# A change to a kernel

A Trainium2 kernel in Tile. Each change is traced through the code before it is run; then its result is given, and at the end why.

## The inputs

The reference program's inputs, by name, type and shape:

~~~text
x: float32 [64, 256, 256]
adj: float32 [64, 256, 256]
L0_gnn_theta: float32 [256, 256]
L0_gnn_W_h: float32 [256, 256]
L0_gnn_W_t: float32 [256, 256]
L0_gnn_b_t: float32 [256]
L0_ffn_W_ih: float32 [1024, 256]
L0_ffn_W_hh: float32 [1024, 256]
L0_ffn_b_ih: float32 [1024]
L0_ffn_b_hh: float32 [1024]
L0_ffn_W_lin: float32 [2, 256]
L0_ffn_b_lin: float32 [2]
L0_ffn_fw_att: float32 [1, 256]
L0_ffn_bw_att: float32 [1, 256]
L1_gnn_W: float32 [256, 256]
L1_gnn_b: float32 [256]
L1_ffn_Wt: float32 [1024, 256]
L1_ffn_bt: float32 [1024]
L1_ffn_sl_cvx: float32 [1024, 8]
L1_ffn_of_cvx: float32 [1024, 8]
L1_ffn_sl_ccv: float32 [1024, 8]
L1_ffn_of_ccv: float32 [1024, 8]
L1_ffn_alpha: float32 [1024]
L1_ffn_Wc: float32 [256, 1024]
L1_ffn_bc: float32 [1024]
L1_ffn_Wg: float32 [256, 1024]
L1_ffn_bg: float32 [1024]
L1_ffn_Wd: float32 [1024, 256]
L1_ffn_bd: float32 [256]
~~~

## The kernel

This version passes the check below. Parts that the changes do not touch are left out, as marked.

~~~python
import math
from contextlib import ExitStack
import concourse.bass as bass
import concourse.tile as tile
from concourse import mybir
from concourse.masks import make_identity
from concourse._compat import with_exitstack
F32 = mybir.dt.float32
F32R = mybir.dt.float32r
BF16 = mybir.dt.bfloat16
I16 = mybir.dt.int16
I32 = mybir.dt.int32
# ... lines 13 to 16 left out
PSUM = bass.MemoryType.PSUM
DRAM = bass.MemoryType.DRAM
P = 128
# ... lines 20 to 30 left out
RANKS = [rank for rank, count in RANK_COUNTS for _ in range(count)]
# ... lines 32 to 34 left out
HINGES = HRANKS[0]
BIG = 1e30
TINY = 1e-12
class Plan:
    class Op:
        def __init__(self, engine, cost, run, needs, at, takes, gives, moved):
# ... lines 41 to 43 left out
            self.ready, self.after, self.behind = 0.0, [], []
            for op in needs:
                op.after.append(self)
    def __init__(self, bufs, far, landing):
        self.bufs, self.far, self.landing = bufs, far, landing
        self.ops, self.last = [], {}
    def add(self, engine, cost, run, needs=(), at=0.0, takes=(), gives=(), moved=0.0, line=None):
        op = self.Op(engine, cost, run, needs, at, takes, gives, moved)
        if line is not None:
            if line in self.last:
                self.last[line].behind.append(op)
# ... lines 55 to 57 left out
        self.ops.append(op)
        return op
    def in_order(self):
        held, slots, until, freed = {}, {}, {}, {}
# ... lines 62 to 64 left out
        waiting = {op.engine: [] for op in self.ops}
        free = dict.fromkeys(waiting, 0.0)
        for op in self.ops:
            if op.left == 0:
                waiting[op.engine].append(op)
# ... lines 70 to 79 left out
        for _ in range(len(self.ops)):
            best = None
            for ops in waiting.values():
                for op in ops:
                    start = start_of(op)
                    if start is not None:
                        key = (start, op.at, op.nth)
                        if best is None or key < best[0]:
                            best = key, op
            (start, _, _), op = best
# ... lines 90 to 94 left out
            for key in op.takes:
                slots[key[0]].append(key)
# ... lines 97 to 104 left out
            for then in op.after + op.behind:
                then.left -= 1
                if then.left == 0:
                    waiting[then.engine].append(then)
            yield op
@with_exitstack
def kernel_body(ctx: ExitStack, tc: tile.TileContext, a: dict, out: bass.AP):
    nc = tc.nc
    B, N, D = a["x"].shape
    H = D
    K = D // P
    NC = N // P
    FF = a["Wt"].shape[0]
    NF = FF // P
    NP = a["sl_cvx"].shape[1]
    NG = 4 * H // P
    assert K == 2 and NC == 2
    const = ctx.enter_context(tc.tile_pool(name="const", bufs=1))
    dram = ctx.enter_context(tc.tile_pool(name="dram", bufs=1, space=DRAM))
    ident = const.tile([P, P], F32, name="ident")
    make_identity(nc, ident)
    ident_b = const.tile([P, P], BF16, name="ident_b")
    nc.vector.tensor_copy(ident_b, ident)
# ... lines 128 to 131 left out
    ones = const.tile([P, N], F32, name="ones")
# ... lines 133 to 135 left out
    BPB = min(8, B)
    NBLK = B // BPB
    TOK = BPB * N
    NT = B * NC
# ... lines 140 to 143 left out
    dis = const.tile([P, NT], F32, name="dis")
    NPR = 4 + 3 * HINGES
    odd = const.tile([P, NF], F32, name="odd")
    prm = const.tile([P, NF, NPR], F32, name="prm")
    num_f = const.tile([P, P], F32, name="num_f")
    with tc.tile_pool(name="num", bufs=1) as pool:
# ... lines 150 to 162 left out
    x1_d = dram.tile([B, N, D], F32, name="x1_d")
# ... lines 164 to 167 left out
    wT_d = dram.tile([D, FF], F32, name="wT_d")
    x2_d = dram.tile([B, N, D], F32, name="x2_d")
    tot_d = dram.tile([B, D], F32, name="tot_d")
    def token_rows(t):
        return t.rearrange("(c p) d -> p c d", p=P)
    def pay_rows(b, of=pay_d):
        blk, n0 = divmod(b * N, NB * P)
        return token_rows(of[blk][n0 : n0 + N, :])
# ... lines 176 to 194 left out
    def transposed(psum, x, b):
        pt = psum.tile([P, 2, 2 * P], F32, name=f"pt_{b}", tag="pt")
        for i in range(2):
            for j in range(2):
                nc.tensor.transpose(
                    pt[:, j, i * P : (i + 1) * P], x[:, i, j * P : (j + 1) * P], ident
                )
        return pt
    ew_d = dram.tile([P, NF, D + 1], BF16, name="ew_d")
    ewT_d = dram.tile([P, K, FF], BF16, name="ewT_d")
    unit_d = dram.tile([FF, 4 * D + NPR], F32, name="unit_d")
    wc_d = dram.tile([D, FF], F32, name="wc_d")
    wg_d = dram.tile([D, FF], F32, name="wg_d")
    wd_d = dram.tile([FF, D], F32, name="wd_d")
    keep_ctx = ExitStack()
    kp = keep_ctx.enter_context(tc.tile_pool(name="kp", bufs=1))
    w_max = kp.tile([P, NF], F32, name="w_max")
    w_min = kp.tile([P, NF], F32, name="w_min")
    def room_of(pool, ranks):
        bins = ranks[0] + 1
        room = pool.tile([P, bins], F32, name=f"room_{bins}")
        for i, n in enumerate(range(bins - 1, -1, -1)):
            nc.gpsimd.memset(room[:, i : i + 1], float(sum(r > n for r in ranks) * P))
        return room
    def sort(sp, psum, need, room, over, tag):
# ... lines 220 to 236 left out
        for j in cols:
            pt = psum.tile([P, 512], F32, name=f"pt_{tag}_{j.start}", tag="pc")
            pt = pt[:, : j.stop - j.start]
            nc.tensor.matmul(pt, ones_b, hot_c[:, j], start=True, stop=True)
            nc.vector.tensor_copy(tot_c[:, j], pt)
# ... lines 242 to 248 left out
        for j in cols:
            pt = psum.tile([P, 512], F32, name=f"pw_{tag}_{j.start}", tag="pc")
            pt = pt[:, : j.stop - j.start]
            nc.tensor.matmul(pt, earlier, hot_c[:, j], start=True, stop=True)
            nc.vector.tensor_tensor(pos_c[:, j], pos_c[:, j], pt, ALU.add)
        nc.vector.tensor_tensor(pos, pos, hot, ALU.mult)
        at = sp.tile([P, nb], F32, name=f"at_{tag}", tag="at")
# ... lines 256 to 264 left out
        pp = psum.tile([P, 2, nb], F32, name=f"pp_{tag}", tag="pc")
        ch = min(nb, 16)
        for i0 in range(0, nb, ch):
            some = slice(i0, i0 + ch)
            rhot = sp.tile([P, ch, P], BF16, name=f"rhot_{tag}_{i0}", tag=f"rhot{i0 // ch % 2}")
            nc.vector.tensor_tensor(
                rhot,
                row[:, some].unsqueeze(2).to_broadcast([P, ch, P]),
# ... lines 273 to 275 left out
            thot = sp.tile([P, ch, 2, nb], BF16, name=f"thot_{tag}_{i0}", tag=f"thot{i0 // ch % 2}")
            nc.vector.tensor_tensor(
                thot[:, :, 0, :],
                til[:, some].unsqueeze(2).to_broadcast([P, ch, nb]),
# ... lines 280 to 282 left out
            nc.vector.tensor_tensor(
                thot[:, :, 1, :],
                thot[:, :, 0, :],
                num_f[:, some].unsqueeze(2).to_broadcast([P, ch, nb]),
# ... lines 287 to 305 left out
    with tc.tile_pool(name="b0", bufs=1) as wp, tc.tile_pool(name="psb", bufs=1, space=PSUM) as psb:
        bias = wp.tile([6, 4 * P], F32, name="bias")
        part = wp.tile([6, 4 * P], F32, name="part")
        cols = wp.tile([P, 2, NG], F32, name="cols")
        for i, n in enumerate(("b_ih", "b_hh")):
# ... lines 311 to 315 left out
        for g in range(4):
            nc.tensor.transpose(
                pb[:, g * P : (g + 1) * P],
                thrice[:, 2 * g : 2 * g + 2, :].rearrange("p j i -> p (j i)"),
                ident,
# ... lines 321 to 327 left out
        def thirds(rows_b, b, part, nth):
            for i in range(3):
                nc.vector.tensor_copy(rows_b, b)
                if i < 2:
                    nc.vector.tensor_tensor(part, b, rows_b, ALU.subtract)
                    later = wp.tile([nth.shape[0], 1], F32, name=f"later_{i}", tag=f"later{nth.shape[0]}")
                    nc.vector.tensor_scalar(later, nth, float(i), None, ALU.is_gt)
                    nc.vector.tensor_tensor(part, part, b, ALU.subtract)
                    nc.vector.tensor_scalar(part, part, later, None, ALU.mult)
                    nc.vector.tensor_tensor(b, b, part, ALU.add)
        thirds(bias6, bias, part, nth)
        nc.vector.tensor_scalar(halves, num_f[:6, :], float(B), None, ALU.is_ge)
        nc.vector.tensor_scalar(halves, halves, second, None, ALU.is_equal)
        b_t = wp.tile([3, D], F32, name="b_t")
        nc.scalar.dma_start(b_t, a["b_t"][0].partition_broadcast(3))
        thirds(b_t3, b_t, part[:3, :D], rows[:3, 0:1])
        b_d = wp.tile([3, D], F32, name="b_d")
        nc.scalar.dma_start(b_d, a["bd"].partition_broadcast(3))
        thirds(b_d3[:, 0, :], b_d, part[:3, :D], rows[:3, 0:1])
# ... lines 347 to 352 stand in the diff
        tc.tile_pool(name="p1", bufs=2) as p1,
        tc.tile_pool(name="l1", bufs=4) as l1,
        tc.tile_pool(name="a1", bufs=3) as a1,
        tc.tile_pool(name="e1", bufs=1) as e1,
        tc.tile_pool(name="u1", bufs=2) as u1,
        tc.tile_pool(name="s1", bufs=4) as s1,
        tc.tile_pool(name="ps_t1", bufs=2, space=PSUM) as ps_t,
        tc.tile_pool(name="ps_f1", bufs=1, space=PSUM) as ps_f,
        tc.tile_pool(name="ps_m1", bufs=1, space=PSUM) as ps_m,
        tc.tile_pool(name="ps_a1", bufs=1, space=PSUM) as ps_a,
        tc.tile_pool(name="ps_d1", bufs=1, space=PSUM) as ps_d,
    ):
        w_thh = wp.tile([P, K, 2 * D], F32, name="w_thh")
# ... lines 366 to 369 left out
        class Batch0:
            def __init__(self, b):
                self.b = b
            def load(self):
                b = self.b
                self.x = l1.tile([P, NC, D], F32, name=f"x_{b}", tag="x")
                self.adjT = a1.tile([P, NC, N], F32, name=f"adjT_{b}", tag="adjT")
                nc.sync.dma_start(self.x, token_rows(a["x"][b]))
                nc.sync.dma_start(self.adjT, token_rows(a["adjT"][b]))
            def enter(self):
                b = self.b
                self.absT = p1.tile([P, NC, N], F32, name=f"absT_{b}", tag="absT")
                nc.scalar.activation(self.absT, self.adjT, AF.Abs)
                self.mom = moments(s1, self.x, b)
            def turn(self):
# ... lines 385 to 399 left out
                pt = transposed(ps_t, xn, b)
                self.xnT = p1.tile([P, K, N], F32, name=f"xnT_{b}", tag="xnT")
                nc.vector.tensor_copy(self.xnT, pt)
            def weigh(self):
                b = self.b
                def product(t, w, row=None):
                    for c in range(NC):
                        if row is not None:
                            nc.tensor.matmul(t[:, c, :], ones_b[:3, :], row, start=True, stop=False)
                        for k in range(K):
                            nc.tensor.matmul(
# ... lines 411 to 413 left out
                                start=(k == 0 and row is None),
# ... lines 415 to 425 left out
                nc.scalar.copy(self.het, pf[:, :, D:])
                pg = ps_m.tile([P, NC, D], F32, name=f"pg_{b}", tag="pg")
                product(pg, w_t, b_t3)
                self.th = e1.tile([P, NC, D], F32, name=f"th_{b}", tag="th")
                nc.scalar.activation(self.th, pg, AF.Tanh, scale=0.5)
            def spread(self):
# ... lines 432 to 447 left out
                nc.scalar.copy(rowsum[:, b * NC : (b + 1) * NC], pa[:, :, D])
                nc.vector.tensor_tensor(o, o, self.het, ALU.subtract)
                nc.vector.scalar_tensor_tensor(o, self.th, 1.0, o, ALU.add, ALU.mult)
# ... lines 451 to 456 left out
            def add(self):
                b = self.b
                x1 = self.x1 = p1.tile([P, NC, D], F32, name=f"x1_{b}", tag="x1")
                nc.vector.scalar_tensor_tensor(x1, self.e, -1.0, self.o, ALU.add, ALU.add)
                nc.sync.dma_start(token_rows(x1_d[b]), x1)
                self.mom = moments(s1, x1, f"1_{b}", "1")
            def leave(self):
                b = self.b
                xn = normalised(p1, self.x1, *self.mom, f"1_{b}")
                pt = transposed(ps_t, xn, f"1_{b}")
                nc.scalar.copy(XT[:, :, :, b], pt)
# ... lines 468 to 471 left out
        def unit_rows(f, j):
            return unit_d[f * P : (f + 1) * P, j * D : (j + 1) * D]
        def unit_tile(f):
# ... lines 475 to 478 left out
            for j, n in ((1, "Wc"), (2, "Wg")):
                w_k = u1.tile([P, K, P], F32, name=f"{n}_{f}", tag="w_k")
                nc.sync.dma_start(
                    w_k, a[n].rearrange("(k p) f -> p k f", p=P)[:, :, f * P : (f + 1) * P]
                )
                pt = ps_t.tile([P, K, P], F32, name=f"p{n}_{f}", tag="pt")
                for k in range(K):
                    nc.tensor.transpose(pt[:, k, :], w_k[:, k, :], ident)
                w_k = u1.tile([P, K, P], F32, name=f"{n}T_{f}", tag="w_k")
                nc.vector.tensor_copy(w_k, pt)
                nc.sync.dma_start(unit_rows(f, j), w_k.rearrange("p k f -> p (k f)"))
            top = u1.tile([P, 1], F32, name=f"w_top_{f}", tag="w_top")
            nc.vector.tensor_reduce(w_max[:, f : f + 1], w_f, AX.X, ALU.max)
            nc.vector.tensor_reduce(w_min[:, f : f + 1], w_f, AX.X, ALU.min)
            nc.vector.tensor_scalar(top, w_max[:, f : f + 1], -BETA, SHIFT, ALU.mult, ALU.add)
            ew_f = u1.tile([P, D + 1], BF16, name=f"ew_f{f}", tag="ew_f")
            nc.gpsimd.memset(ew_f[:, D : D + 1], 1.0)
            nc.scalar.activation(ew_f[:, :D], w_f, AF.Exp, scale=BETA, bias=top)
            nc.sync.dma_start(ew_d[:, f, :], ew_f)
            pe = ps_t.tile([P, K, P], BF16, name=f"pew_{f}", tag="pt")
            for k in range(K):
                nc.tensor.transpose(pe[:, k, :], ew_f[:, k * P : (k + 1) * P], ident_b)
            ewT_f = u1.tile([P, K, P], BF16, name=f"ewT_f{f}", tag="ewT_f")
            nc.vector.tensor_copy(ewT_f, pe)
# ... lines 503 to 508 stand in the diff
                if 0 <= i - late < B:
                    getattr(batches[i - late], piece)()
    TS = 4
    with (
        tc.tile_pool(name="w2", bufs=1) as wp,
        tc.tile_pool(name="p2", bufs=3) as p2,
        tc.tile_pool(name="y2", bufs=2) as y2,
        tc.tile_pool(name="q2", bufs=1) as q2,
        tc.tile_pool(name="q3", bufs=3) as q3,
        tc.tile_pool(name="e2", bufs=1) as ep,
        tc.tile_pool(name="ps_e2", bufs=1, space=PSUM) as ps_e,
        tc.tile_pool(name="ps_g2", bufs=1, space=PSUM) as ps_g,
        tc.tile_pool(name="ps_h2", bufs=1, space=PSUM) as ps_h,
# ... lines 522 to 536 stand in the diff
        w_lin = wp.tile([P, 2, P], F32, name="w_lin")
        lin_d = dram.tile([2, K, P], F32, name="lin_d")
        for i in range(2):
            nc.sync.dma_start(lin_d[i], a["W_lin"][:, :, i].rearrange("p k -> k p"))
        for j in range(2):
            for i in range(2):
                nc.sync.dma_start(w_lin[j * B : (j + 1) * B, i, :], lin_d[i, j].partition_broadcast(B))
        w_more = w_lin[:, 1, :]
        nc.vector.tensor_tensor(w_more, w_more, w_lin[:, 0, :], ALU.subtract)
        twin = wp.tile([P, P], F32, name="twin")
        for j in range(2):
            nc.vector.tensor_tensor(twin[:, j * B : (j + 1) * B], ident[:, :B], ident[:, B:], ALU.add)
        fw = wp.tile([P, P], F32, name="fw")
        bw = wp.tile([P, P], F32, name="bw")
        for n, t in (("fw", fw), ("bw", bw)):
            row_d = dram.tile([K, P], F32, name=f"{n}_d")
            nc.sync.dma_start(row_d, a[n].rearrange("p k -> k p"))
            for j in range(2):
                nc.sync.dma_start(t[j * B : (j + 1) * B, :], row_d[j].partition_broadcast(B))
        def gates_of(w, k, j):
            return w[:, k, :].rearrange("p (g j u) -> p j g u", g=4, j=2)[:, j]
        IFO, G, IF, O = (slice(*i) for i in ((0, 3), (3, 4), (0, 2), (2, 3)))
        bank_ifo, bank_g = (
            [ps_g.tile([P, 4, P], F32, name=f"{n}_{i}") for i in range(2)] for n in ("gates_ifo", "gates_g")
        )
        b_all = wp.tile([P, 4, P], F32, name="b_all")
        def bank(t, which):
            if which is G:
                return bank_g[t % 2][:, 0:1, :]
            return bank_ifo[t % 2][:, which, :]
        def add_to_gates(t, by, w, k, which):
            to = bank(t, which)
            for j in range(2):
                nc.tensor.matmul(
                    to[j * B : (j + 1) * B],
                    by,
                    gates_of(w, k, j)[:, which],
                    start=False,
                    stop=False,
                    tile_position=(0, j * B),
                    skip_group_check=True,
                )
        def project(t, *pieces):
            for k, which in pieces:
                add_to_gates(t, XT[:, k, t, :], w_ih, k, which)
        def steps(t, j):
            return slice(t, t + TS), slice(j * P, (j + 1) * P)
        def x1_steps(t):
            x1 = q3.tile([P, TS, P], F32, name=f"x1s_{t}", tag="x1s")
            for j in range(2):
                nt, du = steps(t, j)
                nc.sync.dma_start(x1[j * B : (j + 1) * B, :, :], x1_d[:, nt, du])
            return x1
        def over_steps(t):
            return t.unsqueeze(1).to_broadcast([P, TS, P])
        def summed(t, h, more):
            nonlocal sums
            x1 = x1_of.pop(0)
            if t + 2 * TS < N:
                x1_of.append(x1_steps(t + 2 * TS))
            yield
            pl = ps_l.tile([P, TS], F32, name=f"pl_{t}", tag="pl")
            nc.tensor.matmul(pl, twin, more, start=True, stop=True)
            was, sums = sums, y2.tile([P, TS + 1, P], F32, name=f"sums_{t}", tag="sums")
            if was is None:
                nc.vector.memset(sums[:, 0, :], 0.0)
# ... lines 603 to 609 stand in the diff
            def add_step(i):
                nc.vector.scalar_tensor_tensor(
                    pre[:, i + 1, :], h[:, i, :], g[:, i : i + 1], pre[:, i, :], ALU.mult, ALU.add
                )
            add_step(0)
            add_step(1)
# ... lines 616 to 621 stand in the diff
            nc.vector.tensor_tensor(x1, x1, w, ALU.add)
            yield
            w = q2.tile([P, TS, P], F32, name=f"wb_{t}", tag="w")
            nc.vector.tensor_tensor(w, pre[:, 1:, :], over_steps(bw), ALU.mult)
            yield
            nc.vector.tensor_tensor(x1, x1, w, ALU.subtract)
            for j in range(2):
                nt, du = steps(t, j)
                nc.sync.dma_start(x2_d[:, nt, du], x1[j * B : (j + 1) * B, :, :])
        for t in range(2):
            nc.tensor.matmul(bank(t, IF), halves, bias6[:, : 2 * P], start=True, stop=True)
            nc.tensor.matmul(
                bank(t, O), halves, bias6[:, 3 * P :], start=False, stop=True, skip_group_check=True
            )
            nc.tensor.matmul(bank(t, G), halves, bias6[:, 2 * P : 3 * P], start=True, stop=True)
# ... lines 637 to 707 stand in the diff
        nc.vector.tensor_scalar(rowsum, rowsum, 1.0, None, ALU.add)
        nc.vector.tensor_scalar(dis, rowsum, 0.0, None, ALU.is_equal)
# ... lines 710 to 716 stand in the diff
        cols = {}
        for n in ("bt", "alpha", "bc", "bg"):
            cols[n] = small(f"e_{n}", NF)
            nc.sync.dma_start(cols[n], a[n])
        z_lo, z_hi = small("z_lo", NF), small("z_hi", NF)
        for z, w, x in ((z_lo, w_min, LARGEST[0]), (z_hi, w_max, LARGEST[1])):
            V.tensor_tensor(z, w, cols["bt"], ALU.add)
            V.tensor_scalar(z, z, x, None, ALU.add)
        share = small("share", 2, NF)
        nc.scalar.activation(share[:, 0, :], cols["alpha"], AF.Sigmoid)
        V.tensor_scalar(share[:, 1, :], share[:, 0, :], -1.0, None, ALU.add)
        is_h, at_h, w_h = (small(n, NF, 2, NP) for n in ("is_h", "at_h", "w_h"))
        early = small("early", NP, NP)
# ... lines 730 to 733 left out
        HF = NF // 2
# ... lines 735 to 742 left out
        def envelope(kind, n, fs):
            def pair(name):
                return ep.tile(four, F32, name=f"{name}_{n}_{fs.start}", tag=name)
            def line(name):
                return ep.tile(wide, F32, name=f"{name}_{n}_{fs.start}", tag=name)
            def unit(name):
                return ep.tile([P, HF], F32, name=f"{name}_{n}_{fs.start}", tag=name)
# ... lines 750 to 819 left out
        prm_u = small("prm_u", NF, NPR)
# ... lines 821 to 823 left out
        for kind, n in enumerate(("cvx", "ccv")):
            for half in range(2):
                envelope(kind, n, slice(half * HF, (half + 1) * HF))
        one = small("one", NF)
# ... lines 828 to 831 left out
        num = [small(f"num_{i}", NF, NH) for i in range(2)]
        cur = is_h
        for i, step in enumerate((1, 2, 4, 8)):
# ... lines 835 to 840 left out
        order = sort(ep, ps_e, cur[:, :, NH - 1], room_of(ep, HRANKS), one[:, 0:1], "u")
        V.tensor_tensor(odd[:, 0:1], odd[:, 0:1], one[:, 0:1], ALU.add)
        order_i = ep.tile([P, NF], I32, name="order_i")
        V.tensor_copy(order_i, order)
        V.tensor_tensor(cur, cur, is_h, ALU.mult)
        sel, tmp = small("sel", NF, NH), small("tmp_h", NF, NH)
        for k in range(HINGES):
            sc, of, sg = (prm_u[:, :, 4 + 3 * k + n] for n in range(3))
            V.tensor_scalar(sel, cur, float(k + 1), None, ALU.is_equal)
            V.tensor_tensor(tmp, sel, w_h, ALU.mult)
            V.tensor_reduce(sc, tmp, AX.X, ALU.add)
            V.tensor_tensor(tmp, sel, at_h, ALU.mult)
            V.tensor_reduce(of, tmp, AX.X, ALU.add)
            V.tensor_scalar(sg, sc, 0.0, None, ALU.is_ge)
            V.tensor_scalar(sg, sg, 2.0, -1.0, ALU.mult, ALU.add)
            V.tensor_tensor(sc, sc, sg, ALU.mult)
            V.tensor_tensor(of, cols["bt"], of, ALU.subtract)
            V.tensor_tensor(of, of, sc, ALU.mult)
# ... lines 859 to 881 stand in the diff
        tc.tile_pool(name="w3", bufs=1) as wp,
        ExitStack() as ctx3,
    ):
        w_g = wp.tile([P, K, D], F32, name="w_g")
        b_g = wp.tile([P, D], F32, name="b_g")
        ew = wp.tile([P, NF, D + 1], BF16, name="ew")
        ewT = wp.tile([P, K, FF], BF16, name="ewT")
        nc.sync.dma_start(ew, ew_d)
        nc.sync.dma_start(ewT, ewT_d)
        nc.sync.dma_start(w_g, a["W"].rearrange("(k p) e -> p k e", p=P))
        nc.sync.dma_start(b_g, a["b"].partition_broadcast(P))
        bufs3 = {
            "x2": 6, "adjT": 6, "tot": 4, "xnT": 3, "hs": 3, "xn": 4, "xc": 4, "ex": 3, "exT": 3, "rT": 3, "xm": 3,
            "pt": 2, "mm": 2, "pc": 4,
        }
        pools3 = {
            n: ctx3.enter_context(
                tc.tile_pool(name=f"{n}3", bufs=k, **({"space": PSUM} if n in ("pt", "mm", "pc") else {}))
# ... lines 900 to 902 left out
        p3 = ctx3.enter_context(tc.tile_pool(name="p3", bufs=10))
# ... lines 904 to 906 left out
        def new3(key, shape, dtype=F32):
            name = "_".join(str(i) for i in key)
            made[key] = pools3[key[0]].tile(shape, dtype, name=f"l3_{name}", tag=key[0])
            return made[key]
        def pieces(b):
            dis_b = dis[:, b * NC : (b + 1) * NC]
# ... lines 913 to 916 left out
            def few(n, *shape):
                small[n] = p3.tile([P, *shape], F32, name=f"{n}_{b}", tag=n)
# ... lines 919 to 939 left out
            def offset():
# ... lines 941 to 962 left out
            def diagonal():
                for c in range(NC):
                    diag = got("adjT")[:, c, c * P : (c + 1) * P]
                    nc.gpsimd.tensor_tensor(diag, diag, ident, ALU.add)
            def turn():
                pt, xn = new3(("pt", b), [P, K, N]), made["xn", b, 1]
                for c in range(NC):
                    for k in range(K):
                        nc.tensor.transpose(pt[:, k, c * P : (c + 1) * P], xn[:, c, k * P : (k + 1) * P], ident)
            def keep():
                nc.scalar.copy(new3(("xnT", b), [P, K, N]), got("pt"))
            def by_weight():
                ph = new3(("mm", b, 1), [P, NC, D])
                for c in range(NC):
                    for k in range(K):
                        nc.tensor.matmul(
                            ph[:, c, :],
# ... lines 980 to 1033 left out
            def turn_powers():
                pe = new3(("pc", b, "e"), [P, K, N], BF16)
# ... lines 1036 to 1040 left out
            def keep_powers():
                nc.scalar.copy(new3(("exT", b), [P, K, N], BF16), made["pc", b, "e"])
            def totals(f0):
                def run():
                    pz = new3(("pc", b, f0), [P, 2, N])
# ... lines 1046 to 1055 left out
            def inverse(f0):
                def run():
                    rT = new3(("rT", b), [P, NF, N], BF16) if f0 == 0 else got("rT")
                    nc.scalar.activation(
                        rT[:, f0 : f0 + 2, :].bitcast(I16),
                        made["pc", b, f0].bitcast(I32),
# ... lines 1062 to 1066 left out
            def shares(c):
                def run():
                    pu = new3(("pc", b, "u", c), [P, D + 1])
                    for f in range(NF):
                        nc.tensor.matmul(
                            pu,
# ... lines 1073 to 1075 left out
                            stop=(f == NF - 1),
                        )
                return run
            def choose(c):
                def run():
                    i, xc, pu = b * NC + c, got("xc"), made["pc", b, "u", c]
                    xm = new3(("xm", b), [P, NC, D]) if c == 0 else got("xm")
                    left = few(f"left{c}", 1)
                    nc.vector.scalar_tensor_tensor(
                        xm[:, c, :], pu[:, :D], EVEN, xc[:, c, :], ALU.mult, ALU.is_ge, accum_out=left
                    )
                    nc.vector.reciprocal(left, left)
                    nc.vector.scalar_tensor_tensor(
                        xm[:, c, :], xc[:, c, :], left, pu[:, :D], ALU.mult, ALU.is_gt,
                        accum_out=need[:, i : i + 1],
                    )
                return run
            def keep_sum(c):
                i = b * NC + c
                return lambda: nc.scalar.copy(zinv[:, i : i + 1], made["pc", b, "u", c][:, D : D + 1])
# ... lines 1096 to 1098 left out
            PE, DVE, ACT, POOL, SP = "PE", "DVE", "ACT", "POOL", "SP"
# ... lines 1100 to 1106 left out
            t = put(
                SP, 0.6, load("tot", [P, D], lambda: tot_d[b].partition_broadcast(P)), (), ["tot"], at=early, moved=0.4
            )
            adj = put(
                SP, 0.6, load("adjT", [P, NC, N], lambda: token_rows(a["adjT"][b])), (), ["adjT"], at=early, moved=0.7
            )
            x = put(DVE, 0.68, add_tot, [x, t], gives=["tot"])
            x = put(DVE, 0.85, spread(2), [x])
            x = put(POOL, 1.3, lambda: (scale(2)(), offset()), [x])
            n1 = put(ACT, 0.84, by_line, [x], [("xn", b, 1)])
            more = put(POOL, 1.27, add_b, [n1])
            adj = put(POOL, 0.9, diagonal, [adj])
            x = put(PE, 0.62, turn, [n1], ["pt"], [("xn", b, 1)])
            x = put(ACT, 0.56, keep, [x], ["xnT"], ["pt"])
            x = put(PE, 1.87, by_weight, [x], [("mm", b, 1)], ["xnT"])
            x = put(ACT, 0.78, weigh, [x], ["hs"], [("mm", b, 1)])
            x = put(PE, 1.87, by_adj, [x, adj], [("mm", b, 2)], ["hs", "adjT"])
            x2 = put(DVE, 0.82, enter, [x, more], gives=[("mm", b, 2)])
            x = put(DVE, 0.85, spread(3), [x2])
            x = put(POOL, 0.95, scale(3), [x])
            n2 = put(DVE, 0.72, normal(3, ("xn", b)), [x], ["xn"], ["x2"])
# ... lines 1128 to 1130 left out
            x = put(DVE, 0.65, tops, [n2])
            lim = put(POOL, 0.6, limits, [x])
            x = put(DVE, 0.58, bound, [lim], ["xc"])
            x = put(ACT, 1.84, powers, [x], ["ex"])
            powered = x
            x = put(PE, 0.5, turn_powers, [x], [("pc", b, "e")], ["ex"])
            ex = put(ACT, 0.54, keep_powers, [x], ["exT"], [("pc", b, "e")])
            done = []
            for f0 in range(0, NF, 2):
                x = put(PE, 0.48, totals(f0), [ex], [("pc", b, f0)], ["exT"])
                done.append(put(ACT, 0.5, inverse(f0), [x] + done[-1:], ["rT"] if f0 == 0 else [], [("pc", b, f0)]))
            picked = []
            for c in range(NC):
                x = put(PE, 0.98, shares(c), done, [("pc", b, "u", c)], ["rT"])
                picked.append(
                    put(
                        DVE, 1.1, choose(c), [x, powered] + picked, ["xm"] if c == 0 else [],
                        [("pc", b, "u", c), "xc"],
                    )
                )
                put(ACT, 0.2, keep_sum(c), [x], gives=[("pc", b, "u", c)])
            x = put(DVE, 0.7, mask, picked, gives=["xn"])
            put(SP, 0.6, store("xm", lambda: pay_rows(b)[:, :, D : 2 * D]), [x], gives=["xm"], moved=0.7)
        for b in range(B):
            pieces(b)
        ENG = mybir.EngineType
        with tc.manual_schedule(engines={ENG.PE, ENG.DVE, ENG.Activation, ENG.Pool, ENG.SP}):
# ... lines 1158 to 1160 left out
    CH = 512
    BPC = CH // N
    NCH = TOK // CH
    class FeedForward:
        def __init__(self, wp, units_sorted):
            self.w_c = wp.tile([P, K, FF], F32, name="w_c")
            self.w_gt = wp.tile([P, K, FF], F32, name="w_gt")
            self.w_d = wp.tile([P, NF, D], F32, name="w_d")
            wc, wg, wd = (wc_d, wg_d, wd_d) if units_sorted else (a["Wc"], a["Wg"], a["Wd"])
# ... lines 1170 to 1175 left out
            if units_sorted:
                col["bc"], col["bg"] = prm[:, :, 2], prm[:, :, 3]
                return
            for n in ("bt", "alpha", "bc", "bg"):
                col[n] = wp.tile([P, NF], F32, name=f"col_{n}")
                nc.scalar.dma_start(col[n], a[n])
            lines = self.lines = {}
            for n in ("sl_cvx", "of_cvx", "sl_ccv", "of_ccv"):
                lines[n] = wp.tile([P, NF, NP], F32, name=f"lines_{n}")
                nc.scalar.dma_start(lines[n], a[n].rearrange("(t p) j -> p t j", p=P))
            self.s_a = wp.tile([P, NF], F32, name="s_a")
            self.s_b = wp.tile([P, NF], F32, name="s_b")
            nc.scalar.activation(self.s_a, col["alpha"], AF.Sigmoid)
# ... lines 1189 to 1191 left out
        def classical(self, xr, tag):
            both = []
            for n, wgt, bias, func in (
                ("cl", self.w_c, self.col["bc"], AF.Gelu),
                ("gg", self.w_gt, self.col["bg"], AF.Sigmoid),
            ):
                res = self.cgp.tile([P, NF, CH], F32, name=f"{n}_{tag}", tag=n)
                for f in range(NF):
                    pc = self.ps_c.tile([P, CH], F32, name=f"pc_{n}_{tag}_{f}", tag="pc")
                    for k in range(K):
                        nc.tensor.matmul(
                            pc,
# ... lines 1204 to 1208 left out
                    nc.scalar.activation(res[:, f, :], pc, func, bias=bias[:, f : f + 1])
                both.append(res)
            return both
        def fused(self, f, t, cl, gg, out, tag):
            ends = []
            for n, op in (("cvx", ALU.max), ("ccv", ALU.min)):
                end = self.p4.tile([P, CH], F32, name=f"{n}_{tag}_{f}", tag=n)
                for j in range(NP):
                    u = end
                    if j:
                        u = self.u4.tile([P, CH], F32, name=f"u_{n}_{tag}_{f}_{j}", tag="u")
# ... lines 1220 to 1228 left out
                ends.append(end)
# ... lines 1230 to 1237 left out
        def down(self, fused, res, tag):
            po = self.ps_o.tile([P, NC, D], F32, name=f"po_{tag}", tag="po")
            for c in range(NC):
                nc.tensor.matmul(po[:, c, :], ones[0:1, :P], self.b_d, start=True, stop=False)
                for f in range(NF):
                    nc.tensor.matmul(
# ... lines 1244 to 1247 left out
                        stop=(f == NF - 1),
                    )
                nc.vector.tensor_tensor(res[c], res[c], po[:, c, :], ALU.add)
    with ExitStack() as ctx4:
        wp = ctx4.enter_context(tc.tile_pool(name="w4", bufs=1))
# ... lines 1253 to 1256 left out
        with (
            tc.tile_pool(name="s4", bufs=1) as sp,
            tc.tile_pool(name="ps_s4", bufs=2, space=PSUM) as ps_s,
# ... lines 1260 to 1270 left out
        nc.vector.tensor_scalar(minus, ident, -1.0, None, ALU.mult)
        bufs = {
            "pay": 5, "xr": 3, "tk": 12, "row": 14, "acc": 8, "cl": 4, "gg": 4, "u": 4, "fu": 12, "sum": 3,
            "pc": 2, "pa": 1, "pv": 2, "po": 1, "top": 1,
        }
        pools = {
            n: ctx4.enter_context(
                tc.tile_pool(name=f"{n}4", bufs=k, **({"space": PSUM} if n in ("pc", "pa", "pv", "po", "top") else {}))
# ... lines 1279 to 1282 left out
        def place(i, of):
            j = i % NB
            return bass.IndirectOffsetOnAxis(ap=perm[i // NB][:, of, j : j + 1], axis=0)
        GT = CH // P
        NGR = NT // GT
        mixed = [[] for _ in range(NGR)]
        for j in range(NT):
            least = min((m for m in mixed if len(m) < GT), key=lambda m: sum(RANKS[k] for k in m))
            least.append(j)
        UNITS = [f for pair in zip(range(NF), range(NF - 1, -1, -1)) for f in pair][:NF]
        AHEAD = 0.4
        PE, DVE, ACT, POOL = "PE", "DVE", "ACT", "POOL"
        plan = Plan(bufs, far=0.4, landing=3.5)
        tiles = {}
        def new(key, shape, dtype=F32):
            name = "_".join(map(str, key))
            tiles[key] = pools[key[0]].tile(shape, dtype, name=name, tag=key[0])
            return tiles[key]
        def fetch_pay(g, q, i):
            def run():
                pay = new(("pay", g, q), [P, 2, D])
                nc.gpsimd.indirect_dma_start(
# ... lines 1305 to 1307 left out
        def pick(g, q, r, step):
            def run():
                xm = tiles["pay", g, q][:, 1, :]
                if r == 0 and step == 0:
                    tk = pools["tk"]
                    tiles["val", g, q] = tk.tile([P, BINS], F32, name=f"val_{g}_{q}", tag="val")
                    tiles["num", g, q] = tk.tile([P, BINS], U32, name=f"num_{g}_{q}", tag="num")
# ... lines 1315 to 1322 left out
        def turn_x(g, q):
            def run():
                if q == 0:
                    new(("xr", g), [P, K, CH])
                pt = new(("pc", g, q), [P, K, P])
# ... lines 1328 to 1357 left out
        def classical(g, f, n):
            wgt = ff.w_c if n == "cl" else ff.w_gt
            def run():
                pc = new(("pc", g, n, f), [P, CH])
# ... lines 1362 to 1374 left out
                    tiles["pc", g, n, f],
# ... lines 1376 to 1397 left out
        def hinge(g, f, k):
            sc, of, _ = (prm[:, f, 4 + 3 * k + n : 5 + 3 * k + n] for n in range(3))
# ... lines 1400 to 1402 left out
        def add_hinge(g, f, k):
            def run():
                pv, sg = tiles["pv", g, f], prm[:, f, 6 + 3 * k : 7 + 3 * k]
                nc.vector.scalar_tensor_tensor(pv, tiles["u", g, f, k], sg, pv, ALU.mult, ALU.add)
            return run
        def gate(g, f):
# ... lines 1409 to 1411 left out
        def more(g, f):
# ... lines 1413 to 1447 left out
        for g in range(NGR):
            n_all = max(1, sum(RANKS[i] - 1 for i in mixed[g]))
            done, kept, ends = 0, [], []
            for q, i in enumerate(mixed[g]):
# ... lines 1452 to 1466 left out
                pc, xr = ("pc", g, q), ("xr", g)
# ... lines 1468 to 1491 left out
            for part in range(NF // 2):
                kinds = ("gg", "cl") if part % 2 else ("cl", "gg")
                for j, (n, f) in enumerate((n, f) for n in kinds for f in UNITS[2 * part : 2 * part + 2]):
                    at, pc = g + 0.7 + part / 4 + j / 16, ("pc", g, n, f)
# ... lines 1496 to 1526 left out
        ENG = mybir.EngineType
        with tc.manual_schedule(engines={ENG.PE, ENG.DVE, ENG.Activation, ENG.Pool}):
# ... lines 1529 to 1545 left out
    with tc.If(bad > 0):
        with (
            tc.tile_pool(name="w5", bufs=1) as wp,
            tc.tile_pool(name="acc5", bufs=1) as accp,
            tc.tile_pool(name="xb5", bufs=3) as xbp,
            tc.tile_pool(name="p5", bufs=2) as p4,
            tc.tile_pool(name="u5", bufs=3) as u4,
            tc.tile_pool(name="cg5", bufs=1) as cgp,
            tc.tile_pool(name="ps_c5", bufs=4, space=PSUM) as ps_c,
            tc.tile_pool(name="ps_o5", bufs=3, space=PSUM) as ps_o,
        ):
# ... lines 1557 to 1564 left out
            with tc.For_i(0, NBLK, 1) as blk:
                acc = [accp.tile([P, TOK], F32, name=f"accg{f}", tag=f"acc{f}") for f in range(NF)]
                for j in range(BPB):
# ... lines 1568 to 1571 left out
                    pt = ps_c.tile([P, K, N], F32, name=f"ptg_{j}", tag="pc")
# ... lines 1573 to 1670 left out
~~~

## The check

Each version is built for the chip and then run in the instruction-level simulator with its race detector on. The run must end, and the outputs must be finite and agree with the reference within bounds. A version can fail by a data race, a semaphore race, a deadlock, NaN or inf, wrong values, a read of memory that it has not written, or a refusal by the build. The simulator fills memory that was never written with NaN and refuses most reads of bytes that still belong to an earlier tile. Tile gives a tile its slot at its first write; tiles of one tag take their slots in the order in which the code first writes them, while other ready work may be reordered; a deadlock over slots is found when the kernel is built.

## Change 1, to the kernel above

~~~diff
--- before.py
+++ after.py
@@ -347,6 +347,13 @@
         nc.vector.tensor_copy(b_d3[:, 1, :], b_d3[:, 0, :])
     xt_ctx = ExitStack()
     xt_pool = xt_ctx.enter_context(tc.tile_pool(name="xt", bufs=1))
+    w_ih = xt_pool.tile([P, K, 4 * H], F32, name="w_ih")
+    def load_gates(w, n):
+        for j, gate in enumerate((0, 1, 3, 2)):
+            nc.sync.dma_start(
+                w[:, :, j * H : (j + 1) * H],
+                a[n].rearrange("(k p) g -> p k g", p=P)[:, :, gate * H : (gate + 1) * H],
+            )
     XT = xt_pool.tile([P, K, N, B], F32, name="XT")
     with (
         tc.tile_pool(name="w1", bufs=1) as wp,
@@ -503,6 +510,8 @@
             nc.sync.dma_start(ewT_d[:, :, f * P : (f + 1) * P], ewT_f)
         batches = [Batch0(b) for b in range(B)]
         for i in range(B + 4):
+            if i == B // 2:
+                load_gates(w_ih, "W_ihT")
             if 4 <= i < 4 + NF:
                 unit_tile(i - 4)
             for piece, late in order:
@@ -522,15 +531,8 @@
         tc.tile_pool(name="ps_l2", bufs=1, space=PSUM) as ps_l,
     ):
         assert 2 * B == P and H == D
-        w_ih = wp.tile([P, K, 4 * H], F32, name="w_ih")
         w_hh = wp.tile([P, K, 4 * H], F32, name="w_hh")
-        GATES = (0, 1, 3, 2)
-        for w, n in ((w_ih, "W_ihT"), (w_hh, "W_hhT")):
-            for i, gate in enumerate(GATES):
-                nc.sync.dma_start(
-                    w[:, :, i * H : (i + 1) * H],
-                    a[n].rearrange("(k p) g -> p k g", p=P)[:, :, gate * H : (gate + 1) * H],
-                )
+        load_gates(w_hh, "W_hhT")
         b_lin = wp.tile([P, 2], F32, name="b_lin")
         nc.sync.dma_start(b_lin, a["b_lin"].partition_broadcast(P))
         nc.vector.tensor_tensor(b_lin[:, 0:1], b_lin[:, 1:2], b_lin[:, 0:1], ALU.subtract)
@@ -603,7 +605,10 @@
             else:
                 nc.scalar.copy(sums[:, 0, :], was[:, TS, :])
             pre = sums
-            nc.vector.scalar_tensor_tensor(x1, h, 2.0, x1, ALU.mult, ALU.add)
+            def add_h():
+                nc.vector.scalar_tensor_tensor(x1, h, 2.0, x1, ALU.mult, ALU.add)
+            if t + TS < N:
+                add_h()
             yield
             g = y2.tile([P, TS], F32, name=f"g_{t}", tag="g")
             nc.vector.tensor_scalar(g, pl, b_lin[:, 0:1], 0.0, ALU.add, ALU.is_gt)
@@ -616,6 +621,9 @@
             yield
             add_step(2)
             add_step(3)
+            if t + TS == N:
+                yield
+                add_h()
             w = q2.tile([P, TS, P], F32, name=f"wf_{t}", tag="w")
             nc.vector.tensor_tensor(w, pre[:, :TS, :], over_steps(fw), ALU.mult)
             yield
@@ -637,71 +645,8 @@
         nc.scalar.copy(b_all[:, IFO, :], bank(0, IFO))
         nc.scalar.copy(b_all[:, G, :], bank(0, G))
         project(0, *((k, which) for k in range(K) for which in (IFO, G)))
-        c_prev = hT = h_buf = h_was = more_was = sums = None
-        parts = []
-        x1_of = [x1_steps(0), x1_steps(TS)]
-        ENG = mybir.EngineType
-        def gate_of(h, more, i):
-            junk = q2.tile([P, P], F32, name=f"junk_{t}_{i}", tag="junk")
-            nc.vector.scalar_tensor_tensor(
-                junk, h[:, i, :], 1.0, w_more, ALU.mult, ALU.mult, accum_out=more[:, i : i + 1]
-            )
-        with tc.manual_schedule(engines={ENG.PE, ENG.Activation, ENG.DVE}):
-            for t in range(N):
-                def recur(which):
-                    for k in range(K if t else 0):
-                        add_to_gates(t, hT[:, k, :], w_hh, k, which)
-                sg = p2.tile([P, 2, P], F32, name=f"sg_{t}", tag="sg")
-                gt = p2.tile([P, P], F32, name=f"gt_{t}", tag="gt")
-                so = p2.tile([P, P], F32, name=f"so_{t}", tag="so")
-                cc = p2.tile([P, P], F32, name=f"cc_{t}", tag="cc")
-                th = p2.tile([P, P], F32, name=f"th_{t}", tag="th")
-                recur(IF)
-                nc.scalar.activation(sg, bank(t, IF), AF.Sigmoid)
-                recur(G)
-                nc.scalar.activation(gt, bank(t, G)[:, 0, :], AF.Tanh)
-                if t + 1 < N:
-                    project(t + 1, (0, G))
-                recur(O)
-                nc.scalar.activation(so, bank(t, O)[:, 0, :], AF.Sigmoid)
-                if t + 1 < N:
-                    project(t + 1, (0, IFO), (1, IF))
-                if t == 0:
-                    nc.vector.tensor_tensor(cc, sg[:, 0, :], gt, ALU.mult)
-                else:
-                    nc.vector.tensor_tensor(cc, sg[:, 1, :], c_prev, ALU.mult)
-                    nc.vector.tensor_tensor(gt, sg[:, 0, :], gt, ALU.mult)
-                    nc.vector.tensor_tensor(cc, cc, gt, ALU.add)
-                nc.scalar.activation(th, cc, AF.Tanh)
-                if t > 0:
-                    gate_of(h_buf, more, (t - 1) % TS)
-                if t % TS == 0:
-                    h_was, more_was = h_buf, more if t else None
-                    h_buf = p2.tile([P, TS, P], F32, name=f"h_{t}", tag="h")
-                    more = y2.tile([P, TS], F32, name=f"more_{t}", tag="more")
-                    if t:
-                        parts.append(summed(t - TS, h_was, more_was))
-                h = h_buf[:, t % TS, :]
-                nc.vector.tensor_tensor(h, so, th, ALU.mult)
-                ph = ps_h.tile([P, K, B], F32, name=f"ph2_{t}", tag="ph2")
-                nc.tensor.transpose(ph.rearrange("p k b -> p (k b)"), h, ident)
-                if t + 1 < N:
-                    project(t + 1, (1, G), (1, O))
-                hT = p2.tile([P, K, B], F32, name=f"hT_{t}", tag="hT")
-                nc.vector.tensor_copy(hT, ph)
-                if t + 2 < N:
-                    nc.scalar.copy(bank(t, IFO), b_all[:, IFO, :])
-                    nc.scalar.copy(bank(t, G), b_all[:, G, :])
-                parts = [part for part in parts if next(part, part) is not part]
-                c_prev = cc
-            gate_of(h_buf, more, TS - 1)
-            parts.append(summed(N - TS, h_buf, more))
-            while parts:
-                parts = [part for part in parts if next(part, part) is not part]
-        total = wp.tile([P, P], F32, name="total")
-        nc.vector.tensor_tensor(total, sums[:, TS, :], bw, ALU.mult)
-        for j in range(2):
-            nc.sync.dma_start(tot_d[:, j * P : (j + 1) * P], total[j * B : (j + 1) * B, :])
+        behind = ExitStack()
+        behind.enter_context(tc.high_priority(offset=-2000))
         some = wp.tile([P, NT], F32, name="some")
         mhalves = wp.tile([P, NT], F32, name="mhalves")
         nc.gpsimd.memset(mhalves, -0.5)
@@ -710,7 +655,6 @@
         nc.vector.tensor_scalar(some, dis, -1.0, 1.0, ALU.mult, ALU.add)
         nc.vector.tensor_tensor(dis, dis, rowsum, ALU.add)
         nc.gpsimd.tensor_tensor(dis, dis, mhalves, ALU.pow)
-        nc.vector.tensor_tensor(dis, dis, some, ALU.mult)
         V = nc.vector
         def small(name, *shape):
             return ep.tile([P, *shape], F32, name=name)
@@ -859,23 +803,109 @@
         for k, n in enumerate(("bc", "bg")):
             V.tensor_copy(prm_u[:, :, 2 + k], cols[n])
         nc.sync.dma_start(unit_d.rearrange("(t p) e -> p t e", p=P)[:, :, 4 * D :], prm_u)
-        for f in range(NF):
-            rows_f = ep.tile([P, 4 * D + NPR], F32, name=f"rows_f{f}", tag="rows_f")
-            nc.gpsimd.indirect_dma_start(
-                rows_f, None, unit_d, bass.IndirectOffsetOnAxis(ap=order_i[:, f : f + 1], axis=0)
-            )
-            V.tensor_copy(prm[:, f, :], rows_f[:, 4 * D :])
-            nc.sync.dma_start(wd_d[f * P : (f + 1) * P, :], rows_f[:, 3 * D : 4 * D])
-            for j, t_d in enumerate((wT_d, wc_d, wg_d)):
-                pt = ps_e.tile([P, K, P], F32, name=f"pu_{f}_{j}", tag="pc")
-                for k in range(K):
-                    c0 = j * D + k * P
-                    nc.tensor.transpose(pt[:, k, :], rows_f[:, c0 : c0 + P], ident)
-                w_k = ep.tile([P, K, P], F32, name=f"w_k{f}_{j}", tag="d")
-                V.tensor_copy(w_k, pt)
-                nc.sync.dma_start(
-                    t_d.rearrange("(k p) f -> p k f", p=P)[:, :, f * P : (f + 1) * P], w_k
+        behind.close()
+        def over_the_steps():
+            for _ in range(16):
+                yield
+            nc.vector.tensor_tensor(dis, dis, some, ALU.mult)
+            for _ in range(48):
+                yield
+            for f in range(NF):
+                rows_f = ep.tile([P, 4 * D + NPR], F32, name=f"rows_f{f}", tag="rows_f")
+                nc.gpsimd.indirect_dma_start(
+                    rows_f, None, unit_d, bass.IndirectOffsetOnAxis(ap=order_i[:, f : f + 1], axis=0)
                 )
+                for _ in range(4):
+                    yield
+                V.tensor_copy(prm[:, f, :], rows_f[:, 4 * D :])
+                nc.sync.dma_start(wd_d[f * P : (f + 1) * P, :], rows_f[:, 3 * D : 4 * D])
+                yield
+                for j, t_d in enumerate((wT_d, wc_d, wg_d)):
+                    pt = ps_e.tile([P, K, P], F32, name=f"pu_{f}_{j}", tag="pu")
+                    for k in range(K):
+                        c0 = j * D + k * P
+                        nc.tensor.transpose(pt[:, k, :], rows_f[:, c0 : c0 + P], ident)
+                        yield
+                    w_k = ep.tile([P, K, P], F32, name=f"w_k{f}_{j}", tag="w_k")
+                    V.tensor_copy(w_k, pt)
+                    nc.sync.dma_start(
+                        t_d.rearrange("(k p) f -> p k f", p=P)[:, :, f * P : (f + 1) * P], w_k
+                    )
+                    yield
+        c_prev = hT = h_buf = h_was = more_was = sums = None
+        parts, aside = [], over_the_steps()
+        x1_of = [x1_steps(0), x1_steps(TS)]
+        ENG = mybir.EngineType
+        def gate_of(h, more, i):
+            junk = q2.tile([P, P], F32, name=f"junk_{t}_{i}", tag="junk")
+            nc.vector.scalar_tensor_tensor(
+                junk, h[:, i, :], 1.0, w_more, ALU.mult, ALU.mult, accum_out=more[:, i : i + 1]
+            )
+        with tc.manual_schedule(engines={ENG.PE, ENG.Activation, ENG.DVE}):
+            for t in range(N):
+                def recur(which):
+                    for k in range(K if t else 0):
+                        add_to_gates(t, hT[:, k, :], w_hh, k, which)
+                sg = p2.tile([P, 2, P], F32, name=f"sg_{t}", tag="sg")
+                gt = p2.tile([P, P], F32, name=f"gt_{t}", tag="gt")
+                so = p2.tile([P, P], F32, name=f"so_{t}", tag="so")
+                cc = p2.tile([P, P], F32, name=f"cc_{t}", tag="cc")
+                th = p2.tile([P, P], F32, name=f"th_{t}", tag="th")
+                recur(IF)
+                nc.scalar.activation(sg, bank(t, IF), AF.Sigmoid)
+                recur(G)
+                nc.scalar.activation(gt, bank(t, G)[:, 0, :], AF.Tanh)
+                if t + 1 < N:
+                    project(t + 1, (0, G))
+                recur(O)
+                nc.scalar.activation(so, bank(t, O)[:, 0, :], AF.Sigmoid)
+                if t + 1 < N:
+                    project(t + 1, (0, IFO), (1, IF))
+                if t == 0:
+                    nc.vector.tensor_tensor(cc, sg[:, 0, :], gt, ALU.mult)
+                else:
+                    nc.vector.tensor_tensor(cc, sg[:, 1, :], c_prev, ALU.mult)
+                    nc.vector.tensor_tensor(gt, sg[:, 0, :], gt, ALU.mult)
+                    nc.vector.tensor_tensor(cc, cc, gt, ALU.add)
+                nc.scalar.activation(th, cc, AF.Tanh)
+                if t > 0:
+                    gate_of(h_buf, more, (t - 1) % TS)
+                if t % TS == 0:
+                    h_was, more_was = h_buf, more if t else None
+                    h_buf = p2.tile([P, TS, P], F32, name=f"h_{t}", tag="h")
+                    more = y2.tile([P, TS], F32, name=f"more_{t}", tag="more")
+                    if t:
+                        parts.append(summed(t - TS, h_was, more_was))
+                h = h_buf[:, t % TS, :]
+                nc.vector.tensor_tensor(h, so, th, ALU.mult)
+                next(aside, None)
+                ph = ps_h.tile([P, K, B], F32, name=f"ph2_{t}", tag="ph2")
+                nc.tensor.transpose(ph.rearrange("p k b -> p (k b)"), h, ident)
+                if t + 1 < N:
+                    project(t + 1, (1, G), (1, O))
+                hT = p2.tile([P, K, B], F32, name=f"hT_{t}", tag="hT")
+                nc.vector.tensor_copy(hT, ph)
+                if t + 2 < N:
+                    nc.scalar.copy(bank(t, IFO), b_all[:, IFO, :])
+                    nc.scalar.copy(bank(t, G), b_all[:, G, :])
+                parts = [part for part in parts if next(part, part) is not part]
+                c_prev = cc
+            for _ in aside:
+                pass
+            gate_of(h_buf, more, TS - 1)
+            final = summed(N - TS, h_buf, more)
+            next(final)
+            next(final)
+            parts = [part for part in parts if next(part, part) is not part]
+            next(final)
+            next(final)
+            total = wp.tile([P, P], F32, name="total")
+            nc.vector.tensor_tensor(total, sums[:, TS, :], bw, ALU.mult)
+            for j in range(2):
+                nc.sync.dma_start(tot_d[:, j * P : (j + 1) * P], total[j * B : (j + 1) * B, :])
+            parts.append(final)
+            while parts:
+                parts = [part for part in parts if next(part, part) is not part]
     xt_ctx.close()
     keep_ctx.close()
     with (
~~~

### Trace

1. The diff, hunk by hunk.
 - Hunk 1: `w_ih` moves into `xt_pool`; `load_gates` loads four column blocks from SP.
 - Hunk 2: `load_gates(w_ih, "W_ihT")` is called at `i == B // 2`.
 - Hunk 3: `w_ih` leaves `wp`; `w_hh` is loaded by the helper.
 - Hunk 4: in `summed`, the `x1 = 2h + x1` operation becomes `add_h`, called early unless `t + TS == N`.
 - Hunk 5: the last part gets one more `yield`, then `add_h()`, before the `w` tile of tag `w`.
 - Hunk 6: the recurrence is moved down; `behind` lowers the priority of the `some`, `dis` and envelope work.
 - Hunk 7: `dis * some` leaves its place.
 - Hunk 8: `over_the_steps` issues that product and the unit reordering among the steps, with PSUM tag `pu` and SBUF tag `w_k`; the tail around `final` and `total` is rewritten.

2. `w_ih`: with `2 * B == P`, B = 64; K = 2 and D = H = 256. The tile takes 2 * 1024 * 4 = 8 KiB per partition. In the second phase this only replaces the same tile of `wp`. In the first phase it is 8 KiB more beside `XT` (2 * 256 * 64 * 4 = 128 KiB). The first phase's total cannot be formed, because several tiles stand in left-out lines.

3. Are the gate columns the same? The old loop used `GATES = (0, 1, 3, 2)` with destination block i; `load_gates` enumerates the same tuple. Block 2 takes gate 3, block 3 takes gate 2. The call at i = 32 is inside `range(68)`, so all of `w_ih` is written before `project(0, ...)` reads it.

4. PSUM of the second phase. `gates_ifo_0/1` and `gates_g_0/1` are each [P, 4, P] fp32, 2 KiB, one bank: four banks. `ph2` takes one, `pl` one, `pc` of `ps_e` one, and the new `pu` (1 KiB, padded to a bank) one. The sum of the printed tags is 8, and the Trainium skill page on PSUM gives 8 banks per partition. A further `ps_e` tag in the left-out lines would exceed it, but none is printed.

5. `over_the_steps`: are its slots released by earlier instructions? `rows_f` has one slot. For f = 0 it is filled by an indirect DMA on GpSimd, read by `V.tensor_copy`, the `wd_d` store and six transposes, all traced before f = 1's fetch. `pu` is written by two transposes, then read by the copy into `w_k`, before the next `pu`. `w_k` is read by its store, traced before the next `w_k`. Each order runs forward, and `for _ in aside: pass` drains what remains. PE writes `pu` in its own bank, so no gate bank is shared.

6. `dis`: the product with `some` now comes after 16 yields, in the 17th step. `some`, `mhalves` and the `pow` are traced earlier, and Tile's tracked dependences give the waits on them. Its readers in the third phase come after the whole block. This closes, apart from how the scheduler mixes the lowered work into the manual order, which no printed line tells.

7. `summed`, ordinary part, cut at its yields:
 - s1: pop `x1`, prefetch.
 - s2: `pl`, new `sums`, copy of `was`, `add_h`.
 - s3: `g`, steps 0 and 1.
 - s4: steps 2 and 3, write `wf`.
 - s5: `x1 += wf`.
 - s6: write `wb`.
 - s7: `x1 -= wb`, stores.
 
 Both `wf` and `wb` are made by `q2.tile(..., tag="w")`, and `q2` has `bufs=1`. There is therefore one slot for all of them.

8. A first and a middle trip. The part for steps 0 to 3 is appended at t = 4 and runs s1 to s4 at t = 4, 5, 6, 7, then s5, s6, s7 at t = 8, 9, 10. The next part writes its `wf` at t = 11, after s7 at t = 10. At t = 128 the pattern is the same: the part of 120 finishes at 130, and that of 124 writes `wf` at 131. The single slot suffices.

9. The end of the loop. With N = 256, the part of 248 is appended at t = 252 and has run s1 to s4 after t = 255: `wf_248` is written and not yet read. `parts` holds only this part.

10. The new tail. `final = summed(252, ...)`. The first `next` is s1. The second is s2, without `add_h` since 252 + 4 == 256. `sums_252` copies `sums_248[:, TS]`, complete since s4. The slot of `sums_244` is free: its `wb` product came at t = 253. Then `parts` advances: part 248 does s5, `x1 += wf_248`, which ends `wf_248`. Two more `next(final)` do steps 0 to 3 and stop at the new yield. `total` reads `sums[:, TS, :]`, written by step 3, so its value is whole.

11. After `parts.append(final)`, the list is [part 248, final]. Round 1: part 248 does s6 and writes `wb_248`, taking the slot of tag `w`. In the same round `final` resumes past the new yield, calls `add_h()`, and issues
 `nc.vector.tensor_tensor(w, pre[:, :TS, :], over_steps(fw), ALU.mult)` into `wf_252`, also tag `w`. Round 2: part 248 does s7, `tensor_tensor(x1, x1, w, ALU.subtract)`, the only read of `wb_248`.

12. Can the scheduler put the subtract ahead of the `wf_252` product? All three are VectorE instructions inside `tc.manual_schedule(engines={ENG.PE, ENG.Activation, ENG.DVE})`, which holds DVE to the code's order. The DVE order is write `wb_248`, `add_h`, write `wf_252`, read `wb_248`. The write of `wf_252` needs the slot, the slot is released only by the read of `wb_248`, and that read stands behind the write. That is a cycle.

13. Did the old tail have it? It appended the part of 252 unstarted: rounds gave 248:s5 with 252:s1, s6 with s2, s7 with s3, and only then 252:s4 wrote `wf_252`. The old distance was enough; advancing `final` four times while part 248 moved once removed it.

14. Weighing. The gate load, the `pu` bank and the `aside` tiles close on the printed lines; the first-phase space stays unformed. The cycle of step 12 does not depend on timing and is met while slots are assigned, so the build is expected to report a deadlock over tag `w` of `q2`.

Verdict before the run: it deadlocks (chance of passing: 3 in 100).

### Result

The version deadlocked.

~~~text
DeadlockException: Deadlock detected!
Tile wf_252_19572 (needed by I-19573, InstTensorTensor from kernel.py::628) is waiting for a slot of tag 'w' of pool 'q2' (bufs=1); all of that tag's slots are held by wb_248_19569.
If the tiles on a line above must be live at the same time, raise bufs= for their tag or give some of them another tag.
  line 1697, in kernel: with tile.TileContext(nc) as tc:
~~~

## Trying a fix

Steps 11 and 12 found this fault: the message's `wf_252_19572`, needed by I-19573, waits for the one slot of tag `w` in `q2`, held by `wb_248_19569`. The repair traces part 248's subtract before `wf_252`; one more advance supplies this without more space.

~~~diff
--- before.py
+++ after.py
@@ -904,4 +904,5 @@
             for j in range(2):
                 nc.sync.dma_start(tot_d[:, j * P : (j + 1) * P], total[j * B : (j + 1) * B, :])
+            parts = [part for part in parts if next(part, part) is not part]
             parts.append(final)
             while parts:
~~~

The added advance writes `wb_248` alone. The first round after the append then traces its subtract, which ends part 248, before `final` calls `add_h()` and writes `wf_252`. The single slot is therefore free in VectorE order, and `total` stays where the change put it. No tile or byte is added. What remains open is what the deadlock may have hidden: the work among the steps. Chance of passing: 87 in 100.

The patched version passed the check.

The run confirms that the patched version builds and passes; it was not run on a chip. The patch cures the fault for the check: it keeps the early `total` and the single slot. Part 248 is now one piece further on when `final` resumes, so the write of `wb_248` no longer shares a round with a piece of `final`. Separate tags for `wf` and `wb` would also break this cycle, at the price of 2 KiB more per partition; that was not run, and the left-out lines do not show whether the space is there. No run tested the other hunks alone.

## Why change 1 failed

The deciding rule is that tiles of one tag are first written in code order, and that a tag with one slot, as `w` of `q2` here, has one holder at a time. It comes from the statement of the check and the message; `tc.manual_schedule` adds that DVE keeps the traced order. Before the change the last part entered the closing rounds unstarted, so its `wf` write came one round after the read that freed the slot.

On a chip. The build stops while the instructions are being ordered, so no program exists and nothing reaches a chip.

The trace in hindsight. Step 12 decided the case, on the positions worked out in steps 7 to 11, and these hold. Step 13's account of the old rounds also holds.

Steps 2 and 6 left doubts resting on left-out lines and on the scheduler: first-phase space and the lowered-priority work. The failing build did not settle the lowered-priority work. The patched version keeps those lines and passes, which settles them for the check. It also fits the bank sum of 8 in step 4, with no further PSUM tile live beside the printed ones.

To carry over. When generators that share the slots of one tag are advanced by hand under a manual schedule, list the write and last read of every tile of that tag in issue order through the tail. Shifting the distance between two generators can put a write that needs a slot ahead of the read that frees it.
